# A change to a kernel

A Trainium2 kernel in raw Bass. Each change is traced through the code before it is run; then its result is given, and at the end why.

## The inputs

The reference program's inputs, by name, type and shape:

~~~text
x: float32 [16, 256, 256]
ctx_1024: float32 [16, 256, 256]
L0_xattn_Wq1: float32 [16, 256, 16]
L0_xattn_bq1: float32 [16, 16]
L0_xattn_Wk1: float32 [16, 256, 16]
L0_xattn_bk1: float32 [16, 16]
L0_xattn_Wv1: float32 [16, 256, 16]
L0_xattn_bv1: float32 [16, 16]
L0_xattn_Wo1: float32 [256, 256]
L0_xattn_bo1: float32 [256]
L0_xattn_Wq2: float32 [16, 256, 16]
L0_xattn_bq2: float32 [16, 16]
L0_xattn_Wk2: float32 [16, 256, 16]
L0_xattn_bk2: float32 [16, 16]
L0_xattn_Wv2: float32 [16, 256, 16]
L0_xattn_bv2: float32 [16, 16]
L0_xattn_Wo2: float32 [256, 256]
L0_xattn_bo2: float32 [256]
L0_ffn_W_gate: float32 [256, 8]
L0_ffn_b_gate: float32 [8]
L0_ffn_W1: float32 [8, 256, 256]
L0_ffn_b1: float32 [8, 256]
L0_ffn_W2: float32 [8, 256, 256]
L0_ffn_b2: float32 [8, 256]
~~~

## The kernel

This version passes the check below. Parts that the changes do not touch are left out, as marked.

~~~python
from contextlib import ExitStack
import concourse.bass as bass
from concourse import mybir
F32 = mybir.dt.float32
F32R = mybir.dt.float32r
BF16 = mybir.dt.bfloat16
U32 = mybir.dt.uint32
ALU = mybir.AluOpType
ACT = mybir.ActivationFunctionType
AX = mybir.AxisListType
P = 128
B = 16
S = 256
D = 256
H = 16
HD = D // H
E = 8
EPS = 1e-5
C2 = D // P
HALF = H // 2
HI, LO = 0, 1
# ... lines 22 to 25 left out
DMA_INC = 16
FILL_DMAS = 2 * len(BLOCKS)
SMALL = 8
WQ1, WK1, WV1, WQO, WK2, WV2, WO2 = range(7)
BQ1, BK1, BQ2, BK2, BO1, B1 = 0, 2, 4, 6, 8, 10
NBCOL = B1 + 2 * E
# ... lines 32 to 46 stand in the diff
def per(name):
    return PER_SEQUENCE.get(name, 1)
def at(p, k):
    return p[0] + k, p[1] + k
def exists(p):
    return 0 <= p[1] < B
def unit_before(layer, p):
    near, far = (("B", at(p, -2)), ("A", at(p, -1))) if layer == "A" else (("A", at(p, 1)), ("B", at(p, -1)))
    return near if exists(near[1]) else far if exists(far[1]) else None
def job_before(n, j):
    for back in range(1, 4 * len(JOBS)):
        turn, place = divmod(n - 2 * back, len(JOBS))
        _, _, name, off, number = JOBS[place]
        p = at(j, turn + off)
        if exists(p):
            return name, p, number
        if j[1] + turn < -1:
            return None
    return None
# ... lines 66 to 80 stand in the diff
    with ctx:
        def sb(name, shape, dt):
            return ctx.enter_context(nc.sbuf_tensor(name, shape, dt))
        def sem(name):
            return ctx.enter_context(nc.semaphore(name))
        w_att = sb("w_att", [P, 7, 2, C2, D], F32R)
        w_up = sb("w_up", [P, E, 2, C2, D], F32R)
        w_down = sb("w_down", [P, E, 2, C2, D], F32R)
        wg_raw = sb("wg_raw", [P, C2, E], F32)
        wg_sb = sb("wg_sb", [P, 2, C2, E], F32R)
        bias = sb("bias", [P, NBCOL], F32)
        rows = sb("rows", [P, 3, D], F32)
        bg_sb = sb("bg_sb", [P, E], F32)
        b2_sb = sb("b2_sb", [E, D], F32)
        cst = sb("cst", [P, NCONST], F32)
        stack = {c: sb(f"stack{c}", [P, HALF, 2, S], F32R) for c in "AB"}
        staging = sb("staging", [P, 4, C2, S], F32R)
        val = {c: sb(f"val{c}", [P, 2, H, 2 * HD], F32) for c in "AB"}
        act_t = sb("act_t", [P, 2, C2, S], F32R)
        h_t = sb("h_t", [P, 2, C2, S], F32R)
        o_t = sb("o_t", [P, 2, C2, S], F32R)
        ctx_raw = sb("ctx_raw", [P, C2, S], F32)
        prob = sb("prob", [P, HALF, 2 * S], F32)
        hid = sb("hid", [P, 2, 2, C2, S], F32R)
# ... lines 105 to 110 stand in the diff
        mx = {c: sb(f"mx{c}", [P, 2, H], F32) for c in "AB"}
        mrow = sb("mrow", [HALF, S], F32R)
        rden = sb("rden", [P, H], F32)
        stats = sb("stats", [P, 2, 6], F32)
        mv = sb("mv", [P, 2, 2], F32)
        rstd = sb("rstd", [P, 2], F32)
        gate = sb("gate", [P, 2, E], F32)
        top = sb("top", [P, 2, E], F32)
        top_at = sb("top_at", [P, 2, E], U32)
        top_f = sb("top_f", [P, 2, E], F32)
        first = sb("first", [P, 2, E], F32)
        second = sb("second", [P, 2, E], F32)
        wexp = sb("wexp", [P, 2, E], F32)
        wexp_t = sb("wexp_t", [E, S], F32)
# ... lines 125 to 134 left out
        raw_lo = sem("raw_lo")
# ... lines 136 to 142 left out
        ctx_loaded = sem("ctx_loaded")
        out_stored = sem("out_stored")
        ln1 = sem("ln1")
        ln2 = sem("ln2")
        ctx_split = sem("ctx_split")
        res_ready = sem("res_ready")
        acc_ready = sem("acc_ready")
        y_added = sem("y_added")
        gate_step = sem("gate_step")
        relu_done = sem("relu_done")
        hid_hi = sem("hid_hi")
        hid_lo = sem("hid_lo")
# ... lines 155 to 160 left out
        masked = sem("masked")
        av_done = {c: sem(f"av_done{c}") for c in "AB"}
        heads_out = {c: sem(f"heads_out{c}") for c in "AB"}
        inverted = {c: sem(f"inverted{c}") for c in "AB"}
# ... lines 165 to 170 stand in the diff
        def alone(engine):
            engine.sem_inc(passed, 1)
        block = ctx.enter_context(nc.Block())
        RAW = [("att", WQ1), ("att", WK1), ("att", WV1), ("att", WK2), ("att", WV2), ("att", WO2)]
        ATT = len(RAW)
        RAW += [(m, e) for e in range(E) for m in ("up", "down")]
        def raw_slot(n):
            return heads[:, 2 * (n % 4):2 * (n % 4) + 2, :]
# ... lines 179 to 181 left out
        def _(sp):
            sp.dma_start(bias[:], bcol).then_inc(small_in, DMA_INC)
            sp.dma_start(cst[:], const).then_inc(small_in, DMA_INC)
            sp.dma_start(rows[:], brow.partition_broadcast(P)).then_inc(small_in, DMA_INC)
            sp.dma_start(bg_sb[:], bg.partition_broadcast(P)).then_inc(small_in, DMA_INC)
            sp.dma_start(b2_sb[:], b2).then_inc(small_in, DMA_INC)
            sp.dma_start(wg_raw[:], wg.rearrange("(c p) e -> p c e", p=P)).then_inc(small_in, DMA_INC)
            sp.dma_start(x_in[:], x[0].rearrange("(t p) d -> p t d", p=P)).then_inc(x_loaded, DMA_INC)
            sp.dma_start(relu[:, 0], watt[7].rearrange("(c p) n -> p c n", p=P)).then_inc(small_in, DMA_INC)
            sp.dma_start(acc[:], watt[WQO].rearrange("(c p) n -> p c n", p=P)).then_inc(small_in, DMA_INC)
            def load_raw(n):
                kind, i = RAW[n]
                src = {"att": watt, "up": w1, "down": w2}[kind][i]
                if n >= 4:
                    sp.wait_ge(raw_lo, n - 3)
                sp.dma_start(raw_slot(n), src.rearrange("(c p) n -> p c n", p=P)).then_inc(raw_in[n % 4], DMA_INC)
            for n in range(ATT + 4):
# ... lines 199 to 208 stand in the diff
                if exists(at(p, -1)):
                    sp.wait_ge(st_done[layer], H * p[0] - HALF * (1 - half))
                for c in range(2):
                    for r, (q, k) in enumerate(BLOCKS):
                        low = (P // 2) * c + HD * r
                        sp.dma_start(
                            stack[layer][low:low + HD, 4 * half:4 * half + 4, :, :].bitcast(F32),
                            staging[(P // 2) * c:(P // 2) * (c + 1), q:k + 1:k - q, half, :].bitcast(F32),
                        ).then_inc(filled[layer, half], DMA_INC)
            def maxima(layer, p, half):
                sp.wait_ge(read["mt" + layer], 2 * p[0] + half + 1)
# ... lines 220 to 226 stand in the diff
                    maxima("A", a, 1)
                if exists(at(j, 2)):
                    sp.wait_ge(done["xt"], j[0] + 2)
                    alone(sp)
                    sp.dma_start(x_in[:], x[j[0] + 2].rearrange("(t p) d -> p t d", p=P)).then_inc(x_loaded, DMA_INC)
                if exists(nxt):
# ... lines 233 to 261 stand in the diff
            for c in "AB":
                nc.gpsimd.memset(val[c][:], 1.0).then_inc(ones_set, 1)
                nc.gpsimd.memset(stack[c][:, :, :, :].bitcast(F32), -1.0).then_inc(ones_set, 1)
            pool.wait_ge(small_in, SMALL * DMA_INC)
            nc.gpsimd.tensor_copy(wg_sb[:, HI], wg_raw[:]).then_inc(wg_split, 1)
            pool.wait_ge(wg_split, 1)
            nc.gpsimd.tensor_tensor(wg_sb[:, LO], wg_raw[:], wg_sb[:, HI], ALU.subtract).then_inc(wg_split, 1)
            def split_context(p):
                pool.wait_ge(ctx_loaded, DMA_INC * (p[0] + 1))
                v1 = at(p, 1) if exists(at(p, 1)) else p
                pool.wait_ge(done["v1"], v1[0] + 1)
                if exists(at(p, -1)):
                    pool.wait_ge(done["v2"], p[0])
                alone(pool)
                nc.gpsimd.tensor_copy(act_t[:, HI], ctx_raw[:]).then_inc(ctx_split, 1)
                pool.wait_ge(ctx_split, 2 * p[0] + 1)
                nc.gpsimd.tensor_tensor(act_t[:, LO], ctx_raw[:], act_t[:, HI], ALU.subtract).then_inc(ctx_split, 1)
            def root(counter, p):
# ... lines 280 to 291 stand in the diff
                            diagonal = prob[:, step % HALF, P:3 * P].rearrange("p (b q) -> p b q", b=2)
                            alone(pool)
                            nc.gpsimd.affine_select(out=diagonal, in_=diagonal, compare_op=ALU.is_ge, fill=0.0, base=0,
# ... lines 295 to 300 stand in the diff
                        if (slot, step) == (0, 4) and exists(old):
                            pool.wait_ge(res_loaded, DMA_INC * (old[0] + 1))
                            for t in range(2):
                                nc.gpsimd.tensor_tensor(x_res[:, t], x_res[:, t], rows[:, 2], ALU.add).then_inc(res_ready, 1)
                        if (slot, step) == (1, 3) and exists(a):
                            split_context(a)
            iterations(nc.gpsimd, body)
        def mrow_free(engine, name, p, number):
            c = name[-1]
            if number == 1:
                engine.wait_ge(mrow_in[c, 0], DMA_INC * (p[0] + 1))
            else:
                before = unit_before(c, p)
                if before:
                    engine.wait_ge(mrow_in[before[0], 1], DMA_INC * (before[1][0] + 1))
        def o_t_free(engine, layer, p):
            if layer == "A":
                if exists(at(p, -2)):
                    engine.wait_ge(done["wo"], p[0] - 1)
                elif exists(at(p, -1)):
                    engine.wait_ge(done["q2"], p[0])
            elif exists(at(p, 1)):
                engine.wait_ge(done["q2"], p[0] + 2)
            else:
                engine.wait_ge(done["wo"], p[0])
        def staging_free(engine, name, p):
            before = unit_before("A" if name[-1] == "1" else "B", p)
            if before:
                for half in range(2):
                    engine.wait_ge(filled[before[0], half], FILL_DMAS * DMA_INC * (before[1][0] + 1))
        @block.scalar
        def _(act):
            act.wait_ge(small_in, SMALL * DMA_INC)
            def raw_high(n):
                kind, i = RAW[n]
                act.wait_ge(raw_in[n % 4], DMA_INC * (n // 4 + 1))
                nc.scalar.activation(split_to(kind, i, HI), raw_slot(n), ACT.Copy).then_inc(raw_hi, 1)
# ... lines 338 to 353 left out
            def heads_copy(layer, p, half):
# ... lines 355 to 358 left out
                nc.scalar.activation(heads[:, 2 * half:2 * half + 2, :],
                                     o_bank[half][:, :].rearrange("p (g q) -> p g q", g=2), ACT.Copy) \
                    .then_inc(heads_out[layer], 1)
            def evacuate(n, name, p, number):
                g = g_bank[n % 2][:, :].rearrange("p (c s) -> p c s", c=2)
                if name not in high and name not in ("w1", "mtA", "mtB"):
                    return
                act.wait_ge(done[name], count(name, p, number))
                if name in ("xt", "ht"):
                    if name == "xt" and exists(at(p, -2)):
                        act.wait_ge(done["v2"], p[0] - 1)
                    elif name == "xt" and exists(at(p, -1)):
                        act.wait_ge(done["v1"], p[0])
                    if name == "ht" and exists(at(p, -1)):
                        act.wait_ge(done["w1"], E * p[0])
                    nc.scalar.activation((act_t if name == "xt" else h_t)[:, HI], g, ACT.Copy).then_inc(high[name], 1)
                elif name in ("mtA", "mtB"):
                    mrow_free(act, name, p, number)
                    nc.scalar.activation(mrow[:], g_bank[n % 2][0:HALF, 0:S], ACT.Copy).then_inc(read[name], 1)
                elif name in ("otA", "otB"):
                    o_t_free(act, name[-1], p)
# ... lines 380 to 390 stand in the diff
                                                   bias=bias[:, B1 + 2 * number + c:B1 + 2 * number + c + 1])
                        ins.then_inc(hid_hi, 1)
                else:
                    col, place = {"q1": (BQ1, QHI), "k1": (BK1, KHI), "q2": (BQ2, QHI), "k2": (BK2, KHI)}[name]
                    staging_free(act, name, p)
                    for c in range(C2):
# ... lines 397 to 403 stand in the diff
                        if exists(p):
# ... lines 405 to 410 stand in the diff
                            heads_copy("A", a, 0)
                        if (slot, step) == (1, 1) and exists(a):
# ... lines 413 to 422 stand in the diff
            def raw_low(n):
                kind, i = RAW[n]
                dve.wait_ge(raw_hi, n + 1)
                nc.vector.tensor_tensor(split_to(kind, i, LO), raw_slot(n), split_to(kind, i, HI), ALU.subtract) \
                    .then_inc(raw_lo, 1)
            for n in range(ATT):
                raw_low(n)
            dve.wait_ge(folded_hi, 1)
            nc.vector.tensor_tensor(w_att[:, WQO, LO, :, :], g_bank[0][:, :].rearrange("p (c n) -> p c n", c=C2),
# ... lines 432 to 449 stand in the diff
            def row_max(layer, p, h):
                dve.wait_ge(s_done[layer], H * p[0] + h + 1)
                if h % HALF == 0 and exists(at(p, -1)):
                    dve.wait_ge(done["mt" + layer], 2 * p[0] + h // HALF - 1)
                col = HALF * (h // HALF) + 4 * (h % 2) + h % HALF // 2
                s = s_bank[h % 2]
                if layer == "B":
                    nc.vector.tensor_reduce(mx["B"][:, :, col:col + 1], s[:, :].rearrange("p (c k) -> p c k", c=2),
                                            AX.X, ALU.max).then_inc(max_done["B"], 1)
                    return
                alone(dve)
                nc.vector.tensor_tensor_reduce(out=s[:, 0:P], in0=s[:, 0:P], in1=cst[:, CAUSAL + P:CAUSAL + 2 * P],
                                               scale=1.0, scalar=-3e38, op0=ALU.add, op1=ALU.max,
                                               accum_out=mx["A"][:, 0, col:col + 1])
                nc.vector.tensor_tensor_reduce(out=s[:, S:2 * S], in0=s[:, S:2 * S], in1=cst[:, CAUSAL:CAUSAL + 2 * P],
                                               scale=1.0, scalar=-3e38, op0=ALU.add, op1=ALU.max,
# ... lines 466 to 475 stand in the diff
                elif name in ("hdA", "hdB"):
                    layer = name[-1]
                    pairs = g_bank[n % 2][:, :].rearrange("p (h e) -> p h e", h=H)
                    nc.vector.reciprocal(rden[:, :].rearrange("p (h e) -> p h e", e=1), pairs[:, :, HD:HD + 1]) \
# ... lines 480 to 483 left out
                    dve.wait_ge(inverted[layer], count(name, p, number))
                    nc.vector.tensor_tensor(o_tok[:, number, :].rearrange("p (h e) -> p h e", h=H), pairs[:, :, 0:HD],
                                            rden[:, :].rearrange("p (h e) -> p h e", e=1).to_broadcast([P, H, HD]),
                                            ALU.mult).then_inc(read[name], 1)
                elif name in ("otA", "otB"):
                    dve.wait_ge(high[name], count(name, p, number))
                    nc.vector.tensor_tensor(o_t[:, LO, number, :], g[:, 0, :], o_t[:, HI, number, :], ALU.subtract) \
                        .then_inc(read[name], 1)
                elif name in ("v1", "v2"):
                    layer = "A" if name == "v1" else "B"
                    if exists(at(p, -1)):
                        dve.wait_ge(av_done[layer], 4 * p[0])
                    for t in range(2):
                        ins = nc.vector.tensor_tensor(val[layer][:, t, :, 0:HD],
                                                      g[:, t, :].rearrange("p (h e) -> p h e", h=H),
                                                      rows[:, 0 if layer == "A" else 1, :].rearrange("p (h e) -> p h e", h=H),
                                                      ALU.add)
# ... lines 501 to 511 stand in the diff
                    if exists(at(p, -1)):
                        dve.wait_ge(done["bw"], p[0])
                    nc.vector.tensor_copy(wexp_t[:], g_bank[n % 2][0:E, 0:S]).then_inc(read["wt"], 1)
                elif name == "bw":
                    order = y_order.index(("bw", 0))
                    dve.wait_ge(y_added, (E + 1) * p[0] + order)
                    nc.vector.tensor_tensor(acc[:], g, acc[:], ALU.add).then_inc(y_added, 1)
                elif name == "w2":
# ... lines 520 to 528 stand in the diff
                    col, hi, lo = {"q1": (BQ1, QHI, QLO), "k1": (BK1, KHI, KLO),
                                   "q2": (BQ2, QHI, QLO), "k2": (BK2, KHI, KLO)}[name]
                    dve.wait_ge(high[name], 2 * (p[0] + 1))
                    for c in range(C2):
                        ins = nc.vector.scalar_tensor_tensor(out=staging[:, lo, c, :], in0=g[:, c, :],
                                                             scalar=bias[:, col + c:col + c + 1], in1=staging[:, hi, c, :],
                                                             op0=ALU.add, op1=ALU.subtract)
                    ins.then_inc(read[name], 1)
            def gating(n, p):
                g = g_bank[n % 2][:, 0:2 * E].rearrange("p (t e) -> p t e", t=2)
                base = 9 * p[0]
                for t in range(2):
                    nc.vector.tensor_tensor(gate[:, t, :], g[:, t, :], bg_sb[:], ALU.add).then_inc(gate_step, 1)
                dve.wait_ge(gate_step, base + 2)
                alone(dve)
                for t in range(2):
                    nc.vector.max(top[:, t, :], gate[:, t, :]).then_inc(gate_step, 1)
                dve.wait_ge(gate_step, base + 4)
# ... lines 547 to 552 stand in the diff
                for t in range(2):
                    for k, place in enumerate((first, second)):
                        ins = nc.vector.tensor_scalar(place[:, t, :], cst[:, EXPERTS:EXPERTS + E], top_f[:, t, k:k + 1],
                                                      top[:, t, k:k + 1], ALU.is_equal, ALU.mult)
                ins.then_inc(gate_step, 1)
# ... lines 558 to 581 stand in the diff
            for o in range(C2):
                for c in range(C2):
                    last = nc.tensor.matmul(g_bank[0][:, o * D:(o + 1) * D], relu[:, 0, c, o * P:(o + 1) * P], acc[:, c, :],
                                            start=(c == 0), stop=(c == C2 - 1))
            last.then_inc(fold_done, 1)
            for o in range(C2):
                for c in range(C2):
                    last = nc.tensor.matmul(g_bank[1][:, o:o + 1], acc[:, c, o * P:(o + 1) * P],
                                            bias[:, BO1 + c:BO1 + c + 1], start=(c == 0), stop=(c == C2 - 1))
            last.then_inc(fold_done, 1)
            pe.wait_ge(folded, 2)
            pe.wait_ge(raw_lo, ATT)
            pe.wait_ge(wg_split, 2)
            pe.wait_ge(ones_set, 4)
            def product(g, weights, data, weights_stay, width=D):
                still, moving = (weights, data) if weights_stay else (data, weights)
                for o in range(2):
                    for c in range(C2):
                        for a, b in ((HI, HI), (HI, LO), (LO, HI)):
                            last = nc.tensor.matmul(g[:, o * width:(o + 1) * width], still[:, a, c, o * P:(o + 1) * P],
                                                    moving[:, b, c, :], start=(c == 0 and a == b),
                                                    stop=(c == C2 - 1 and a == LO))
                return last
            def transpose_chunks(g, data):
                for t in range(2):
                    for c in range(C2):
                        last = nc.tensor.transpose(g[:, c * S + t * P:c * S + (t + 1) * P],
                                                   data[:, t, c * P:(c + 1) * P], cst[:, IDENT:IDENT + P])
                return last
            def job(n, name, p, number, j):
                g = g_bank[n % 2]
                before = job_before(n, j)
                if before:
# ... lines 615 to 620 stand in the diff
                        pe.wait_ge(gate_step, 9 * p0[0] + 2)
                    else:
                        pe.wait_ge(read[name0], count(name0, p0, number0))
                if name == "xt":
                    pe.wait_ge(ln1, 8 * (p[0] + 1))
                    last = transpose_chunks(g, x_in)
                elif name == "ht":
                    pe.wait_ge(ln2, 8 * (p[0] + 1))
                    last = transpose_chunks(g, x_res)
                elif name in ("q1", "k1"):
                    pe.wait_ge(read["xt"], p[0] + 1)
                    last = product(g, w_att[:, WQ1 if name == "q1" else WK1], act_t, True)
                elif name == "v1":
                    pe.wait_ge(read["xt"], p[0] + 1)
                    last = product(g, w_att[:, WV1], act_t, False)
                elif name == "k2":
                    pe.wait_ge(ctx_split, 2 * (p[0] + 1))
                    last = product(g, w_att[:, WK2], act_t, True)
                elif name == "v2":
                    pe.wait_ge(ctx_split, 2 * (p[0] + 1))
                    last = product(g, w_att[:, WV2], act_t, False)
                elif name == "q2":
                    pe.wait_ge(read["otA"], 2 * (p[0] + 1))
                    last = product(g, w_att[:, WQO], o_t, True)
                elif name == "wo":
                    pe.wait_ge(read["otB"], 2 * (p[0] + 1))
                    last = product(g, w_att[:, WO2], o_t, False)
                elif name == "gate":
                    pe.wait_ge(read["ht"], p[0] + 1)
                    last = product(g, wg_sb, h_t, False, width=E)
                elif name == "w1":
                    pe.wait_ge(read["ht"], p[0] + 1)
                    if p[1] == 0:
                        pe.wait_ge(raw_lo, ATT + 2 * number + 1)
                    last = product(g, w_up[:, number], h_t, True)
                elif name == "w2":
                    pe.wait_ge(hid_lo, count("w2", p, number))
                    if p[1] == 0:
                        pe.wait_ge(raw_lo, ATT + 2 * number + 2)
                    last = product(g, w_down[:, number], hid[:, number % 2], False)
                elif name in ("hdA", "hdB"):
                    pe.wait_ge(heads_out[name[-1]], count(name, p, number))
                    for t in range(2):
                        for k in range(2):
                            last = nc.tensor.transpose(g[:, (2 * t + k) * P:(2 * t + k + 1) * P],
                                                       heads[:, 2 * number + k, t * P:(t + 1) * P],
                                                       cst[:, IDENT:IDENT + P])
                elif name in ("otA", "otB"):
                    pe.wait_ge(read["hd" + name[-1]], count(name, p, number))
# ... lines 670 to 672 left out
                elif name == "wt":
                    pe.wait_ge(gate_step, 9 * (p[0] + 1))
                    for t in range(2):
                        last = nc.tensor.transpose(g[0:E, t * P:(t + 1) * P], wexp[:, t, :], cst[:, IDENT:IDENT + P])
                elif name == "bw":
                    pe.wait_ge(read["wt"], p[0] + 1)
# ... lines 679 to 681 left out
                else:
                    layer = name[-1]
                    pe.wait_ge(max_done[layer], H * p[0] + HALF * (number + 1))
                    for t in range(2):
                        last = nc.tensor.transpose(g[0:HALF, t * P:(t + 1) * P],
# ... lines 687 to 694 stand in the diff
                if h >= 2:
                    pe.wait_ge(max_done[layer], H * p[0] + h - 1)
                else:
                    before = unit_before(layer, p)
# ... lines 699 to 706 left out
            def shifted(layer, p, h):
                if h % HALF == 0:
                    pe.wait_ge(mrow_in[layer, h // HALF], DMA_INC * (p[0] + 1))
# ... lines 710 to 722 left out
            def values(layer, p, group):
                ready = masked if layer == "A" else exp_done["B"]
                pe.wait_ge(ready, H * p[0] + 4 * group + 4)
                if group == 0:
                    pe.wait_ge(read["v1" if layer == "A" else "v2"], p[0] + 1)
# ... lines 728 to 732 left out
                base = S * (group % 2)
                for c in range(2):
                    for i in range(4):
                        h = 4 * group + i
                        if layer == "A":
                            src = prob[:, h % HALF, S:2 * S] if c == 0 else prob[:, h % HALF, P:S]
                            lo = base + P * c
                        else:
                            src = prob[:, h % HALF, S * c:S * (c + 1)]
                            lo = base
                        last = nc.tensor.matmul(o[32 * i:32 * i + 32, lo:base + S], val[layer][:, c, h, :], src,
# ... lines 744 to 750 stand in the diff
                    last_unit = ("B", old) if slot == 0 else ("A", a)
                    for step in range(H):
                        if exists(s_unit[1]):
                            scores(*s_unit, step)
                        if exists(t_unit[1]):
                            shifted(*t_unit, step)
                        for n, name, p, number in steps_of(slot, step, j):
                            job(n, name, p, number, j)
                        if step == 1 and exists(last_unit[1]):
                            values(*last_unit, 3)
                        if step in (5, 9, 13) and exists(t_unit[1]):
                            values(*t_unit, (step - 5) // 4)
            iterations(nc.tensor, body)
# ... lines 764 to 785 left out
    before = np.arange(P)[:, None] >= np.arange(P)[None, :]
# ... lines 787 to 800 left out
~~~

## The check

Each version is built for the chip and then run in the instruction-level simulator with its race detector on. The run must end, and the outputs must be finite and agree with the reference within bounds. A version can fail by a data race, a semaphore race, a deadlock, NaN or inf, wrong values, a read of memory that it has not written, or a refusal by the build. The simulator fills memory that was never written with NaN and refuses most reads of bytes that still belong to an earlier tile. The race detector takes semaphore waits and drains, with what follows from them, as order. Queue order serves between TensorE's matmuls and transposes, except in the row-tile case below; on another engine it does not order a compute instruction's write after an earlier compute instruction's read, whatever the distance. It also counts as data races, when nothing orders them, two engines on one PSUM bank and 32-partition quadrant, reads included; two matmuls from different row tiles of one tiling mode into one bank and quadrant; and two Pool instructions in which different Q7 cores both read or both write the same 16 partitions, the cores being counted from each operand's start partition. A wait on an engine's compute instruction covers its earlier compute instructions. Most reads of SBUF or PSUM bytes last written under another tensor's name are refused, padding included.

## Change 1, to the kernel above

~~~diff
--- before.py
+++ after.py
@@ -32,15 +32,14 @@
 IDENT, CAUSAL, EXPERTS, POWER = 0, P, 3 * P, 3 * P + E
 NCONST = POWER + 2
 JOBS = [
-    (0, 0, "v2", -1, 0), (0, 1, "mtA", 0, 1), (0, 2, "xt", 1, 0), (0, 3, "hdB", -2, 1), (0, 4, "q1", 1, 0),
-    (0, 5, "otB", -2, 1), (0, 5, "k1", 1, 0), (0, 6, "wo", -2, 0), (0, 9, "mtB", -1, 0), (0, 9, "ht", -2, 0),
-    (0, 10, "hdA", 0, 0), (0, 10, "gate", -2, 0), (0, 11, "w1", -2, 0), (0, 12, "otA", 0, 0), (0, 12, "w1", -2, 1),
-    (0, 13, "w2", -2, 0), (0, 14, "w1", -2, 2), (0, 15, "w2", -2, 1),
-    (1, 0, "w1", -2, 3), (1, 1, "mtB", -1, 1), (1, 1, "w2", -2, 2), (1, 2, "v1", 1, 0), (1, 3, "hdA", 0, 1),
-    (1, 3, "w1", -2, 4), (1, 4, "w2", -2, 3), (1, 5, "otA", 0, 1), (1, 5, "w1", -2, 5), (1, 6, "q2", 0, 0),
-    (1, 7, "w2", -2, 4), (1, 8, "k2", 0, 0), (1, 9, "mtA", 1, 0), (1, 9, "w1", -2, 6), (1, 10, "hdB", -1, 0),
-    (1, 10, "w2", -2, 5), (1, 11, "w1", -2, 7), (1, 12, "otB", -1, 0), (1, 12, "w2", -2, 6), (1, 13, "wt", -2, 0),
-    (1, 14, "bw", -2, 0), (1, 15, "w2", -2, 7),
+    (0, 0, "w2", -3, 5), (0, 1, "mtA", 0, 1), (0, 2, "v2", -1, 0), (0, 3, "hdB", -2, 1), (0, 3, "w1", -3, 7),
+    (0, 4, "xt", 1, 0), (0, 4, "w2", -3, 6), (0, 5, "otB", -2, 1), (0, 6, "q1", 1, 0), (0, 7, "wo", -2, 0),
+    (0, 8, "k1", 1, 0), (0, 10, "mtB", -1, 0), (0, 10, "w2", -3, 7), (0, 11, "hdA", 0, 0), (0, 11, "ht", -2, 0),
+    (0, 12, "w1", -2, 0), (0, 13, "otA", 0, 0), (0, 13, "gate", -2, 0), (0, 14, "w1", -2, 1), (0, 15, "w2", -2, 0),
+    (1, 0, "w1", -2, 2), (1, 1, "wt", -2, 0), (1, 2, "mtB", -1, 1), (1, 2, "v1", 1, 0), (1, 3, "hdA", 0, 1),
+    (1, 3, "w2", -2, 1), (1, 4, "w1", -2, 3), (1, 5, "otA", 0, 1), (1, 6, "k2", 0, 0), (1, 7, "w2", -2, 2),
+    (1, 8, "q2", 0, 0), (1, 9, "bw", -2, 0), (1, 10, "mtA", 1, 0), (1, 10, "w1", -2, 4), (1, 11, "hdB", -1, 0),
+    (1, 11, "w2", -2, 3), (1, 12, "w1", -2, 5), (1, 13, "otB", -1, 0), (1, 14, "w2", -2, 4), (1, 15, "w1", -2, 6),
 ]
 PER_SEQUENCE = {"mtA": 2, "mtB": 2, "hdA": 2, "hdB": 2, "otA": 2, "otB": 2, "w1": E, "w2": E}
 NAMES = sorted({job[2] for job in JOBS})
@@ -66,15 +65,12 @@
 def steps_of(slot, step, j):
     return [(n, name, at(j, off), number) for n, (s, t, name, off, number) in enumerate(JOBS)
             if (s, t) == (slot, step) and exists(at(j, off))]
-def iterations(engine, body, after_first=None):
-    body((-1, -1))
-    if after_first:
-        after_first()
-    for j in range(3):
+def iterations(engine, body):
+    for j in range(-1, 4):
         body((j, j))
-    with engine.Fori(3, B - 2) as j:
-        body((j, 7))
-    for j in range(B - 2, B + 2):
+    with engine.Fori(4, B - 2) as j:
+        body((j, 8))
+    for j in range(B - 2, B + 3):
         body((j, j))
 def build(nc, x, ctxT, watt, w1, w2, wg, bcol, brow, bg, b2, const, out):
     ctx = ExitStack()
@@ -105,6 +101,7 @@
         relu = sb("relu", [P, 2, C2, S], F32)
         heads = sb("heads", [P, 8, S], F32)
         o_tok = heads[:, 4:6, :]
+        res2 = heads[:, 6:8, :]
         x_in = sb("x_in", [P, 2, D], F32)
         x_res = sb("x_res", [P, 2, D], F32)
         acc = sb("acc", [P, 2, D], F32)
@@ -165,6 +162,9 @@
         done = {n: sem(f"{n}_done") for n in NAMES}
         high = {n: sem(f"{n}_high") for n in ("xt", "ht", "q1", "k1", "q2", "k2", "otA", "otB")}
         read = {n: sem(f"{n}_read") for n in NAMES}
+        y_order = [(name, number) for off in (-2, -3) for _, _, name, o, number in JOBS
+                   if o == off and name in ("w2", "bw")]
+        y_place = {y: n + 1 for n, y in enumerate(y_order)}
         def count(name, p, number):
             return per(name) * p[0] + (number + 1)
         passed = sem("passed")
@@ -199,10 +199,6 @@
                 load_raw(n)
                 if n == 1:
                     sp.dma_start(ctx_raw[:], ctxT[0].rearrange("(c p) s -> p c s", p=P)).then_inc(ctx_loaded, DMA_INC)
-            def experts_weights():
-                for n in range(ATT + 4, len(RAW)):
-                    load_raw(n)
-                sp.wait_ge(raw_lo, len(RAW))
             def fill(layer, p, half):
                 for name in ("q1", "k1") if layer == "A" else ("q2", "k2"):
                     sp.wait_ge(read[name], p[0] + 1)
@@ -220,7 +216,7 @@
                 sp.dma_start(stack[layer][STACK:STACK + P // 2 + 1:P // 2, 4 * half:4 * half + 4, 0, :].bitcast(F32),
                              mrow[:].bitcast(F32)).then_inc(mrow_in[layer, half], DMA_INC)
             def body(j):
-                a, b, nxt, old = at(j, 0), at(j, -1), at(j, 1), at(j, -2)
+                a, b, nxt, old, oldest = (at(j, k) for k in (0, -1, 1, -2, -3))
                 if exists(b):
                     fill("B", b, 1)
                 if exists(a):
@@ -233,29 +229,35 @@
                     fill("A", nxt, 0)
                 if exists(b):
                     maxima("B", b, 0)
+                if exists(oldest):
+                    sp.wait_ge(y_added, (E + 1) * (oldest[0] + 1))
+                    alone(sp)
+                    sp.dma_start(out[oldest[0]].rearrange("(t p) d -> p t d", p=P), acc[:]).then_inc(out_stored, DMA_INC)
                 if exists(b):
                     if exists(old):
                         sp.wait_ge(done["ht"], old[0] + 1)
                     alone(sp)
                     sp.dma_start(x_res[:], x[b[0]].rearrange("(t p) d -> p t d", p=P)).then_inc(res_loaded, DMA_INC)
+                if exists(nxt):
+                    fill("A", nxt, 1)
+                if j[1] == -1:
+                    for n in range(ATT + 4, ATT + 12):
+                        load_raw(n)
                 if exists(b):
                     maxima("B", b, 1)
-                if exists(nxt):
-                    fill("A", nxt, 1)
-                if exists(nxt):
-                    if exists(a):
-                        sp.wait_ge(ctx_split, 2 * (a[0] + 1))
-                        alone(sp)
-                        sp.dma_start(ctx_raw[:], ctxT[nxt[0]].rearrange("(c p) s -> p c s", p=P)).then_inc(ctx_loaded, DMA_INC)
+                if exists(nxt) and exists(a):
+                    sp.wait_ge(ctx_split, 2 * (a[0] + 1))
+                    alone(sp)
+                    sp.dma_start(ctx_raw[:], ctxT[nxt[0]].rearrange("(c p) s -> p c s", p=P)).then_inc(ctx_loaded, DMA_INC)
                 if exists(a):
                     fill("B", a, 0)
                 if exists(nxt):
                     maxima("A", nxt, 0)
-                if exists(old):
-                    sp.wait_ge(y_added, (E + 1) * (old[0] + 1))
-                    alone(sp)
-                    sp.dma_start(out[old[0]].rearrange("(t p) d -> p t d", p=P), acc[:]).then_inc(out_stored, DMA_INC)
-            iterations(nc.sync, body, experts_weights)
+                if j[1] == -1:
+                    for n in range(ATT + 12, len(RAW)):
+                        load_raw(n)
+                    sp.wait_ge(raw_lo, len(RAW))
+            iterations(nc.sync, body)
             sp.wait_ge(out_stored, DMA_INC * B)
         @block.gpsimd
         def _(pool):
@@ -280,12 +282,12 @@
                 pool.wait_ge(counter, 8 * p[0] + 5)
                 nc.gpsimd.tensor_tensor(rstd[:], rstd[:], cst[:, POWER:POWER + 2], ALU.pow).then_inc(counter, 1)
             def body(j):
-                a, b, nxt, old = at(j, 0), at(j, -1), at(j, 1), at(j, -2)
+                a, b, nxt, old = (at(j, k) for k in (0, -1, 1, -2))
                 for slot in range(2):
                     for step in range(H):
                         if (slot, step) == (0, 0) and exists(nxt):
                             root(ln1, nxt)
-                        if (slot, step) == (0, 6) and exists(old):
+                        if (slot, step) == (0, 8) and exists(old):
                             root(ln2, old)
                         if slot == 0 and exists(a):
                             pool.wait_ge(exp_done["A"], H * a[0] + step + 1)
@@ -295,6 +297,7 @@
                                                     pattern=[[0, 2], [1, P]], channel_multiplier=-1).then_inc(masked, 1)
                         for n, name, p, number in steps_of(slot, step, j):
                             if name == "w1":
+                                pool.wait_ge(relu_done, 2 * count("w1", p, number))
                                 pool.wait_ge(hid_hi, 2 * count("w1", p, number))
                                 nc.gpsimd.tensor_tensor(hid[:, number % 2, LO], relu[:, number % 2], hid[:, number % 2, HI],
                                                         ALU.subtract).then_inc(hid_lo, 1)
@@ -380,11 +383,6 @@
                     nc.scalar.activation(o_t[:, HI, number, :], g[:, 0, :], ACT.Copy).then_inc(high[name], 1)
                 elif name == "w1":
                     if number >= 2 or exists(at(p, -1)):
-                        act.wait_ge(hid_lo, E * p[0] + number - 1)
-                    for c in range(C2):
-                        nc.scalar.activation(relu[:, number % 2, c, :], g[:, c, :], ACT.Relu,
-                                             bias=bias[:, B1 + 2 * number + c:B1 + 2 * number + c + 1]).then_inc(relu_done, 1)
-                    if number >= 2 or exists(at(p, -1)):
                         act.wait_ge(done["w2"], E * p[0] + number - 1)
                     for c in range(C2):
                         ins = nc.scalar.activation(hid[:, number % 2, HI, c, :], g[:, c, :], ACT.Relu,
@@ -397,7 +395,7 @@
                         nc.scalar.activation(staging[:, place, c, :], g[:, c, :], ACT.Identity,
                                              bias=bias[:, col + c:col + c + 1]).then_inc(high[name], 1)
             def body(j):
-                a, b, nxt, old = at(j, 0), at(j, -1), at(j, 1), at(j, -2)
+                a, b, nxt, old = (at(j, k) for k in (0, -1, 1, -2))
                 for slot in range(2):
                     layer, p = ("A", a) if slot == 0 else ("B", b)
                     for step in range(H):
@@ -405,6 +403,8 @@
                             exponent(layer, p, step)
                         for job in steps_of(slot, step, j):
                             evacuate(*job)
+                        if slot == 1 and j[1] == -1:
+                            raw_high(ATT + step)
                         if (slot, step) == (0, 1) and exists(old):
                             heads_copy("B", old, 1)
                         if (slot, step) == (0, 9) and exists(a):
@@ -413,10 +413,7 @@
                             heads_copy("A", a, 1)
                         if (slot, step) == (1, 9) and exists(b):
                             heads_copy("B", b, 0)
-            def experts_weights():
-                for n in range(ATT, len(RAW)):
-                    raw_high(n)
-            iterations(nc.scalar, body, experts_weights)
+            iterations(nc.scalar, body)
         @block.vector
         def _(dve):
             dve.wait_ge(small_in, SMALL * DMA_INC)
@@ -432,18 +429,18 @@
                                     w_att[:, WQO, HI, :, :], ALU.subtract).then_inc(folded, 1)
             dve.wait_ge(fold_done, 2)
             nc.vector.tensor_tensor(bias[:, BQ2:BQ2 + 2], g_bank[1][:, 0:2], bias[:, BQ2:BQ2 + 2], ALU.add).then_inc(folded, 1)
-            def normalise(src, dst, counter, p):
-                base = 8 * p[0]
+            def ln_stats(src, counter, p):
                 for t in range(2):
                     nc.vector.bn_stats(stats[:, t, :], src[:, t, :]).then_inc(counter, 1)
-                dve.wait_ge(counter, base + 2)
+            def ln_variance(counter, p):
+                dve.wait_ge(counter, 8 * p[0] + 2)
                 alone(dve)
                 for t in range(2):
                     nc.vector.bn_aggr(mv[:, t, :], stats[:, t, :]).then_inc(counter, 1)
-                dve.wait_ge(counter, base + 4)
+                dve.wait_ge(counter, 8 * p[0] + 4)
                 nc.vector.tensor_scalar(rstd[:, :], mv[:, :, 1], EPS, None, ALU.add).then_inc(counter, 1)
-                dve.wait_ge(counter, base + 5)
-                dve.wait_ge(counter, base + 6)
+            def ln_normalise(src, dst, counter, p):
+                dve.wait_ge(counter, 8 * p[0] + 6)
                 for t in range(2):
                     nc.vector.tensor_scalar(dst[:, t, :], src[:, t, :], mv[:, t, 0:1], rstd[:, t:t + 1],
                                             ALU.subtract, ALU.mult).then_inc(counter, 1)
@@ -466,10 +463,17 @@
                                                accum_out=mx["A"][:, 1, col:col + 1]).then_inc(max_done["A"], 1)
             def evacuate(n, name, p, number):
                 g = g_bank[n % 2][:, :].rearrange("p (c s) -> p c s", c=2)
-                if name in ("w1", "mtA", "mtB"):
+                if name in ("mtA", "mtB"):
                     return
                 dve.wait_ge(done[name], count(name, p, number))
-                if name in ("xt", "ht"):
+                if name == "w1":
+                    if number >= 2 or exists(at(p, -1)):
+                        dve.wait_ge(hid_lo, E * p[0] + number - 1)
+                    for c in range(C2):
+                        nc.vector.tensor_scalar(relu[:, number % 2, c, :], g[:, c, :],
+                                                bias[:, B1 + 2 * number + c:B1 + 2 * number + c + 1], 0.0,
+                                                ALU.add, ALU.max).then_inc(relu_done, 1)
+                elif name in ("xt", "ht"):
                     dve.wait_ge(high[name], p[0] + 1)
                     t = act_t if name == "xt" else h_t
                     nc.vector.tensor_tensor(t[:, LO], g, t[:, HI], ALU.subtract).then_inc(read[name], 1)
@@ -501,11 +505,9 @@
                     ins.then_inc(read[name], 1)
                 elif name == "wo":
                     dve.wait_ge(res_ready, 2 * (p[0] + 1))
-                    if exists(at(p, -1)):
-                        dve.wait_ge(out_stored, DMA_INC * p[0])
-                    nc.vector.tensor_tensor(acc[:], g, x_res[:], ALU.add).then_inc(read["wo"], 1)
+                    nc.vector.tensor_tensor(res2, g, x_res[:], ALU.add).then_inc(read["wo"], 1)
                     dve.wait_ge(read["wo"], p[0] + 1)
-                    normalise(acc, x_norm2, ln2, p)
+                    ln_stats(res2, ln2, p)
                 elif name == "gate":
                     gating(n, p)
                 elif name == "wt":
@@ -520,9 +522,12 @@
                     order = y_order.index(("w2", number))
                     if order or exists(at(p, -1)):
                         dve.wait_ge(y_added, (E + 1) * p[0] + order)
+                    if order == 0 and exists(at(p, -1)):
+                        dve.wait_ge(out_stored, DMA_INC * p[0])
                     for t in range(2):
                         ins = nc.vector.scalar_tensor_tensor(out=acc[:, t, :], in0=g[:, t, :],
-                                                             scalar=wexp[:, t, number:number + 1], in1=acc[:, t, :],
+                                                             scalar=wexp[:, t, number:number + 1],
+                                                             in1=(acc if order else res2)[:, t, :],
                                                              op0=ALU.mult, op1=ALU.add)
                     ins.then_inc(y_added, 1)
                 else:
@@ -547,6 +552,8 @@
                 alone(dve)
                 for t in range(2):
                     nc.vector.max_index(top_at[:, t, :], top[:, t, :], gate[:, t, :]).then_inc(gate_step, 1)
+            def gate_choice(p):
+                base = 9 * p[0]
                 dve.wait_ge(gate_step, base + 6)
                 nc.vector.tensor_copy(top_f[:], top_at[:]).then_inc(gate_step, 1)
                 dve.wait_ge(gate_step, base + 7)
@@ -558,24 +565,31 @@
                 dve.wait_ge(gate_step, base + 8)
                 nc.vector.tensor_tensor(wexp[:], first[:], second[:], ALU.add).then_inc(gate_step, 1)
                 dve.wait_ge(gate_step, base + 9)
-            y_order = [(name, number) for _, _, name, _, number in JOBS if name in ("w2", "bw")]
-            x_norm2 = x_res
             def body(j):
-                a, b, nxt, old = at(j, 0), at(j, -1), at(j, 1), at(j, -2)
+                a, b, nxt, old = (at(j, k) for k in (0, -1, 1, -2))
                 for slot in range(2):
                     layer, p = ("B", b) if slot == 0 else ("A", nxt)
                     for step in range(H):
+                        if exists(p):
+                            row_max(layer, p, step)
                         if (slot, step) == (0, 0) and exists(nxt):
                             dve.wait_ge(x_loaded, DMA_INC * (nxt[0] + 1))
-                            normalise(x_in, x_in, ln1, nxt)
-                        if exists(p):
-                            row_max(layer, p, step)
+                            ln_stats(x_in, ln1, nxt)
+                        if (slot, step) == (0, 1) and exists(nxt):
+                            ln_variance(ln1, nxt)
+                        if (slot, step) == (0, 2) and exists(nxt):
+                            ln_normalise(x_in, x_in, ln1, nxt)
+                        if (slot, step) == (0, 8) and exists(old):
+                            ln_variance(ln2, old)
+                        if (slot, step) == (0, 9) and exists(old):
+                            ln_normalise(res2, x_res, ln2, old)
+                        if (slot, step) == (0, 14) and exists(old):
+                            gate_choice(old)
                         for job in steps_of(slot, step, j):
                             evacuate(*job)
-            def experts_weights():
-                for n in range(ATT, len(RAW)):
-                    raw_low(n)
-            iterations(nc.vector, body, experts_weights)
+                        if slot == 1 and j[1] == -1:
+                            raw_low(ATT + step)
+            iterations(nc.vector, body)
         @block.tensor
         def _(pe):
             pe.wait_ge(small_in, SMALL * DMA_INC)
@@ -615,6 +629,7 @@
                     name0, p0, number0 = before
                     if name0 == "w1":
                         pe.wait_ge(hid_hi, 2 * count("w1", p0, number0))
+                        pe.wait_ge(relu_done, 2 * count("w1", p0, number0))
                     elif name0 in ("w2", "bw"):
                         pe.wait_ge(y_added, (E + 1) * p0[0] + y_place[(name0, number0)])
                     elif name0 == "gate":
@@ -687,8 +702,6 @@
                                                    mx[layer][:, t, HALF * number:HALF * (number + 1)],
                                                    cst[:, IDENT:IDENT + P])
                 last.then_inc(done[name], 1)
-            y_jobs = [(name, number) for _, _, name, _, number in JOBS if name in ("w2", "bw")]
-            y_place = {y: n + 1 for n, y in enumerate(y_jobs)}
             def scores(layer, p, h):
                 if h % HALF == 0:
                     pe.wait_ge(filled[layer, h // HALF], FILL_DMAS * DMA_INC * (p[0] + 1))
@@ -744,7 +757,7 @@
                                                 start=(c == 0), stop=(c == 1), skip_group_check=True)
                 last.then_inc(av_done[layer], 1)
             def body(j):
-                a, b, nxt, old = at(j, 0), at(j, -1), at(j, 1), at(j, -2)
+                a, b, nxt, old = (at(j, k) for k in (0, -1, 1, -2))
                 for slot in range(2):
                     s_unit = ("B", b) if slot == 0 else ("A", nxt)
                     t_unit = ("A", a) if slot == 0 else ("B", b)
~~~

### Trace

1. Hunks in order.
- `JOBS`: reordered; `w2` 5, 6, 7 and `w1` 7 move to offset -3; `g_bank[n % 2]` parities change.
- `iterations`: trips -1..3, `Fori(4, B - 2)`, 14..18; `after_first` goes.
- `res2 = heads[:, 6:8, :]`, shape [128, 2, 256].
- `y_order`, `y_place` are built early, offset -2 first, then -3.
- SP: `experts_weights` goes; raw loads spread through trip -1; the `out` store moves up, for `oldest`.
- Pool: `root(ln2)` moves to (0, 8); a `relu_done` wait is added.
- ScalarE: the `relu` activations and their `hid_lo` wait go; `raw_high` runs in trip -1.
- VectorE: `normalise` splits in three; `w1` evacuation writes `relu` from `g`; `wo` writes `res2`; `out_stored` moves to the first `w2`; `gate_choice` splits off; `raw_low` runs in trip -1.
- TensorE: `relu_done` wait in `job`; the old `y_place` goes.

2. Both engines now evacuate `w1`. ScalarE's `evacuate` does not return for it: `if name not in high and name not in ("w1", "mtA", "mtB"): return`. It waits `act.wait_ge(done[name], count(name, p, number))`, then `act.wait_ge(done["w2"], E * p[0] + number - 1)` only `if number >= 2 or exists(at(p, -1))`, then runs `nc.scalar.activation(hid[:, number % 2, HI, c, :], g[:, c, :], ACT.Relu, ...)`. VectorE's filter is now `if name in ("mtA", "mtB"): return`. It waits `dve.wait_ge(done[name], ...)`, then `hid_lo` under the same condition, then runs `nc.vector.tensor_scalar(relu[:, number % 2, c, :], g[:, c, :], ...)`. Both take `g = g_bank[n % 2][:, :]`, rearranged with `c=2`: the same columns of one bank on all 128 partitions, so all four quadrants.

3. First `w1`: entry `(0, 12, "w1", -2, 0)` has index n = 15 (indices 0 to 10 run from `w2` 5 to `k1`; 11 `mtB`, 12 `w2` 7, 13 `hdA`, 14 `ht`, 15 `w1`), so `g_bank[1]`. It first exists at trip j = 2 with p = 0. `count` is 8·0 + 1 = 1. Both engines wait for `done["w1"] >= 1`, and both skip their second wait, since number is 0 and sequence -1 does not exist. Does any other line order the two reads?
- The `w1` branch on VectorE has no wait on `hid_hi`; the branch on ScalarE has no wait on `relu_done`.
- Other shared banks do carry such a wait: `dve.wait_ge(high[name], p[0] + 1)` for `xt` and `ht`, and `high[name]` again for `otA` and `q1`.
- The added `relu_done` and `hid_hi` waits sit on Pool and TensorE, which come after both reads and order neither against the other.

4. Can an earlier wait order them transitively? `done["w1"]` reaches 1 only when TensorE's `product` ends, and each read is the first instruction after that wait on its engine. For VectorE to follow ScalarE's read, a wait at or before the `tensor_scalar` would have to cover `hid_hi` 1 or a later ScalarE instruction. VectorE's preceding waits are `row_max("B", 1, 12)` on `s_done["B"] >= 29` and the `ht` evacuation on `high["ht"]`. TensorE issues `scores` of step 12 before the `w1` job of step 12, so `s_done` 29 comes before the product and cannot follow ScalarE's read. `high["ht"]` is an earlier ScalarE instruction. In reverse, ScalarE's preceding instruction is `exponent("A", 2, 12)`. Its waits are left out, but they concern attention work issued before this job, and VectorE's `relu` write feeds only `relu_done`, whose consumers come later. The two reads are unordered. The Trainium skill, page "PSUM — Partial Sum Buffer", states that a ScalarE read with a VectorE read on one bank and quadrant raises the collision error, and the check counts that pair as a data race. The same pair recurs for all 8 experts of all 16 sequences. For number 2 the extra waits `hid_lo >= 1` and `done["w2"] >= 1` cover expert 0 only.

5. Does trip -1 stall before that point? SP preloads n = 0..9, and after `fill("A", 0, 1)` loads 10..17. Load 10 waits `raw_lo >= 7`, which is `raw_low(6)` at VectorE slot 1 step 0, after `row_max("A", 0, 0)`. That needs `filled["A", 0]`, issued earlier. Load 17 waits `raw_lo >= 14`, which is `raw_low(13)` at step 7, whose load came before. `maxima("A", 0, 0)` follows; `mtA` number 0 is at (1, 10), and ScalarE reaches it after `raw_high(15)` at step 9, already loaded. Loads 18..21 need `raw_lo` 15..18, steps 8..11. VectorE step 11 needs scores of head 11, issued after the `mtA` job, which needs `max_done >= 8`. No cycle forms. With 16 steps, n runs 6..21 and `len(RAW)` = 6 + 16 = 22, so the final SP wait is met.

6. `res2` shares bytes with `raw_slot(3)` = `heads[:, 6:8]` under the one name `heads`. The last raw use is n = 19 in trip -1, read by `raw_low(19)`. The first `res2` write is at trip 2, with self-waits such as `dve.wait_ge(counter, 8 * p[0] + 2)` in between covering earlier VectorE work. `hdA` and `hdB` read `heads[:, 0:4]` and `o_tok` is 4:6, so neither overlaps.

7. `y_order` is `w2` 0, 1, 2, `bw`, `w2` 3, 4, then 5, 6, 7: 9 entries, equal to `E + 1`. For p = 0, `w2` 0 at (0, 15) reads `res2` and writes `acc`; the store waits `y_added >= 9`, met by `w2` 7 at (0, 10) of trip 3. For p = 1, order 0 waits `y_added >= 9` and `out_stored >= 16`. SP issues that store after `maxima("B", b, 0)`, whose `mtB` is at (0, 10), ahead of (0, 15). The last store is `oldest` = 15 at trip 18, inside `range(14, 19)`.

8. Layer norm counters per sequence: stats 2, aggr 4, `+EPS` 5, Pool root 6, normalise 8. `stats`, `mv` and `rstd` are shared: `ln1` uses steps 0 to 2, `ln2` steps 7 to 9. Between `ln_normalise(ln1)` and `ln_variance(ln2)` stands `dve.wait_ge(read["wo"], ...)`, a wait on a later VectorE instruction. `ht` at (0, 11) waits `ln2 >= 8(p+1)`, reached at step 9.

9. Gating: `gate` at (0, 13) brings `gate_step` to 6, `gate_choice` at (0, 14) to 9, and `w2` 0 at (0, 15) reads `wexp` after `dve.wait_ge(gate_step, base + 9)`. `wexp` of sequence p is last read by `w2` 7 at (0, 10), before the rewrite at (0, 14), with self-waits between.

10. The first `w2` sum now starts from `res2`, the un-normalised `wo` output plus `x_res`. The old code kept that same sum in `acc` and normalised into `x_res`, so the values agree. The new `tensor_scalar` has one PSUM input, one SBUF pointer scalar and an immediate, which VectorE accepts.

11. Weighing: steps 5 to 10 show no deadlock, no unwritten read and no change of values. Steps 2 to 4 show ScalarE and VectorE reading `g_bank[1]` on the same quadrants with only `done["w1"] >= 1` before each, first at trip 2, slot 0, step 12. The lack of order holds on every schedule, so the run is expected to stop there with a data race.

Verdict before the run: it fails with a data race (chance of passing: 4 in 100).

### Result

The version failed with a data race.

~~~text
PsumBankConflict: PSUM bank conflict (core 0): Activation READ(g_bank1) and the earlier DVE READ(g_bank1) both use PSUM bank 7, partitions 0-31, and nothing orders them: the earlier instruction is DVE instruction #342 and engine Activation is only synchronized with DVE instructions through #339.
Prior Instruction I-3275 : DVE TensorScalarPtr out=[dt.float32@relu_set+256:[[1024, 128], [1, 256]]] in=[dt.float32@g_bank1_set+256:[[512, 128], [1, 256]], dt.float32@bias_set+11:[[26, 128], [1, 1]], 0] op0=AluOpType.add reverse0=False op1=AluOpType.max reverse1=False apply_transpose=False is_tensor_scalar_addr=False is_scalar_tensor_tensor=False is_tensor_tensor_scan=False negate_second_output=False  update:S[relu_done]++1
Current Instruction I-1609 : ACT Activation wait:S[w1_done]>=1 out=[dt.float32r@hid_set:[[2048, 128], [1, 256]]] in=[dt.float32@g_bank1_set:[[512, 128], [1, 256]], dt.float32@bias_set+10:[[26, 128], [1, 1]], 1, 0] func=ActivationFunctionType.Relu  update:S[hid_hi]++1
~~~

## Trying a fix

Steps 2 to 4 found it: `I-3275` reads half 1 of expert 0 (`bias` column 11), `I-1609` half 0 (column 10), both from bank 7. The new VectorE branch lacks a `hid_hi` wait, the counterpart of `high` for `xt`; a repair can supply it, for every expert.

~~~diff
--- before.py
+++ after.py
@@ -470,4 +470,5 @@
                     if number >= 2 or exists(at(p, -1)):
                         dve.wait_ge(hid_lo, E * p[0] + number - 1)
+                    dve.wait_ge(hid_hi, 2 * count("w1", p, number))
                     for c in range(C2):
                         nc.vector.tensor_scalar(relu[:, number % 2, c, :], g[:, c, :],
~~~

ScalarE raises `hid_hi` twice per expert, so the wait for `2 * count` puts both VectorE reads after both ScalarE reads, and TensorE already waits for both before the bank is rewritten. A cycle is unlikely: ScalarE waits only for `w2` of number - 2, which precedes this `w1` in `JOBS` order, and `xt` uses the same direction. The run stopped at trip 2, so a later fault in the reordered jobs or the `Fori` may still show. Chance of passing: 78 in 100.

The patched version passed the check.

The run confirms the cause: one wait before VectorE's `tensor_scalar` ends the race, and no second fault shows in the simulator; the patched version was not run on a chip. This cures the fault, since VectorE's reads follow both of ScalarE's for each expert. It gives up the overlap of those reads, which the bank forbids, and the freedom of either engine to read first. VectorE still computes `relu` from PSUM, so the change's split of the work stands. The try's argument against a cycle passed over ScalarE's wait on `done["w1"]` and the waits of `exponent`, which stand in left-out lines; the patched run ended, so no deadlock formed there.

## Why change 1 failed

The rule stands in the check's text and in the Trainium skill, page "PSUM — Partial Sum Buffer": two engines on one bank and 32-partition quadrant collide, read against read included, even at disjoint columns as here. Before the change ScalarE alone read that bank for `w1`, because VectorE's `evacuate` returned early for that name. A run on a chip would be harmed whenever the two reads overlap: the page reports error status 1004 and wrong read data.

The trace in hindsight. Steps 2 to 4 decided it, and their conclusion holds: nothing orders the two reads. One slip in step 3 does not touch the verdict: it calls the `hid_hi` waits on Pool and TensorE added, but the diff adds only the `relu_done` waits there, and the `hid_hi` waits were already present. Step 4 rested partly on left-out lines, the waits of `exponent` and the end of `scores`; the message settles that doubt, since VectorE's read came first and ScalarE was ordered only through VectorE #339. The patched version keeps the new `JOBS`, `res2`, `y_order` and trip -1 loads, so its pass bears out the forecast of steps 5 to 10 that no other fault would show in the simulator.

To carry over. When part of a PSUM evacuation moves to another engine, list every engine that still reads or writes that bank on the same 32-partition quadrants and find what orders their accesses, by semaphore waits or drains and what follows from them; a shared wait on the matmul's completion orders neither against the other, and disjoint columns do not help.
